# A change to a kernel

A Trainium2 kernel in raw Bass. Each change is traced through the code before it is run; then its result is given, and at the end why.

## The inputs

The reference program's inputs, by name, type and shape:

~~~text
x: float32 [1250, 1024]
src: int32 [20000]
dst: int32 [20000]
L0_gnn_W_self0: float32 [1024, 1024]
L0_gnn_W_neigh0: float32 [1024, 1024]
L0_gnn_b0: float32 [1024]
L0_gnn_W_self1: float32 [1024, 1024]
L0_gnn_W_neigh1: float32 [1024, 1024]
L0_gnn_b1: float32 [1024]
L0_mix_Wq: float32 [1024, 1024]
L0_mix_bq: float32 [1024]
L0_mix_Wk: float32 [1024, 1024]
L0_mix_bk: float32 [1024]
L0_mix_Wv: float32 [1024, 1024]
L0_mix_bv: float32 [1024]
L0_mix_Wo: float32 [1024, 1024]
L0_mix_bo: float32 [1024]
L0_ffn_w1: float32 [4096, 1024]
L0_ffn_w2: float32 [1024, 4096]
~~~

## The kernel

This version passes the check below. Parts that the changes do not touch are left out, as marked.

~~~python
from contextlib import ExitStack
import concourse.bass as bass
from concourse import mybir
F32, F16, F8, I32 = mybir.dt.float32, mybir.dt.float16, mybir.dt.float8e4, mybir.dt.int32
ACT = mybir.ActivationFunctionType
ALU = mybir.AluOpType
AXX = mybir.AxisListType.X
RMAX = bass.bass_isa.ReduceOp.max
P = 128
N = 1250
NT = -(-N // P)
NP_ = NT * P
D = 1024
KC = D // P
# ... lines 15 to 19 left out
BANK = 512
QUAD = 4
GS = 32
NG = NP_ // GS
GW = NT * GS
# ... lines 25 to 29 left out
X_SCALE = 2.0 ** 10
# ... lines 31 to 41 left out
NB = NG + 1
LO_UNIT = 256
PARTS = [1] * 4 + [2] * 10 + [3] * 5 + [2]
WK, WV, WQ, WO, WN0, WS0, WN1, WS1 = range(8)
NORM_AT = {1: 6 * BANK, 2: 7 * BANK, 3: 2 * BANK, 4: 2 * BANK, 5: 6 * BANK, 6: 6 * BANK}
MEAN_AT = 6 * BANK
DEG_AT = 7 * BANK
M_BANK = {5: 4, 6: 2, 7: 6}
def gps_kernel(nc, x, src_cols, dst_cols, dst_rows, Wself0, Wneigh0, b0, Wself1, Wneigh1, b1,
               Wq, bq_cols, Wk, bk, Wv, bv, Wo, bo, w_all, w1t, w2t, out):
    ctx = ExitStack()
    with ctx:
        def sb(name, shape, dt):
            return ctx.enter_context(nc.sbuf_tensor(name, shape, dt))
        named = {}
        def S(name):
            if name not in named:
                named[name] = ctx.enter_context(nc.semaphore(name))
            return named[name]
        XH = sb("XH", [P, 2, KC, NP_], F16)
        Zb = sb("Zb", [P, 2 * NT * D], F16)
        S0 = sb("S0", [P, 2 * KC * D], F16)
        S1 = sb("S1", [P, 2 * KC * D], F16)
        AT = sb("AT", [P, NT * NP_], F16)
        STREAM = sb("STREAM", [P, 4, D], F32)
        SPLIT = sb("SPLIT", [P, 2, D], F32)
# ... lines 68 to 74 stand in the diff
        iota_s = sb("iota_s", [P, P], F16)
        ones = sb("ones", [P, P], F32)
        key_m = sb("key_m", [P, ECP], F32)
        key_s = sb("key_s", [P, ECP], F32)
        bnd = sb("bnd", [P, NB], I32)
        NPW = sb("NPW", [P, 8, KC], F32)
        MW = sb("MW", [P, 2, HC], F32)
        st = sb("st", [P, 12], F32)
        mv = sb("mv", [P, 2], F32)
        AM = sb("AM", [P, 4], F32)
        widths = dict(
            magic=1, eps=1, first=NG, chunk1=2, chunk_left=2,
            ln_std=1, ln_rstd=1, p=8, s=8, sq0=1, sq1=1, norm_kv0=1, norm_kv1=1, a_kv0=1, a_kv1=1, c_kv0=1, c_kv1=1,
            sq_q=2, norm_q=2, sq5=5, norm5=5, bq=KC, bq2=KC, bqs=KC, a_q=1, c_q=1, kv_sq=1, norm_m=1, a_m=1,
            c_u=1, inv=1, tmp=1,
# ... lines 90 to 96 left out
        cols = sb("cols", [P, n_cols], F32)
        def col(name):
            return cols[:, first_col[name]:first_col[name] + widths[name]]
        def at(name, i):
            return cols[:, bass.ds(i + first_col[name], 1)]
# ... lines 102 to 109 stand in the diff
        raw = S0[:, :].bitcast(F32).rearrange("p (k n) -> p k n", k=KC)
        Wv_tail = Zb[:, 2 * KC * D:2 * KC * D + 4 * D].bitcast(F32).rearrange("p (k n) -> p k n", k=2)
        Wo_raw = S1[:, :].bitcast(F32).rearrange("p (k n) -> p k n", k=KC)
        qT = Zb[:, :].rearrange("p (h k n) -> p h k n", h=2, k=KC)
        Z = Zb[:, :].rearrange("p (h t n) -> p h t n", h=2, t=NT)
        stream16 = STREAM[:, :, :].rearrange("p a n -> p (a n)").bitcast(F16)
        n_hots = RING * QUAD
        hot_m = stream16[:, 0:n_hots * GW].rearrange("p (r n) -> p r n", r=n_hots)
        hot_s = stream16[:, n_hots * GW:n_hots * (GW + P)].rearrange("p (r n) -> p r n", r=n_hots)
        kv = AT[:, 0:8 * D].rearrange("p (r q n) -> p r q n", r=2, q=4)
        b_kv = AT[:, 8 * D:12 * D].bitcast(F32).rearrange("p (a n) -> p a n", a=2)
# ... lines 121 to 128 left out
        b_out = TMP[:, 1, :]
        u_out = HL[:, :, :, :].rearrange("p a b n -> p a (b n)").bitcast(F32)
        x1_in = AT[:, 0:4 * D].bitcast(F32).rearrange("p (r n) -> p r n", r=2)
        y_out = AT[:, 4 * D:8 * D].bitcast(F32).rearrange("p (r n) -> p r n", r=2)
        w1q = S0[:, :].bitcast(F8)[:, 0:KC * HID].rearrange("p (k n) -> p k n", k=KC)
# ... lines 134 to 140 left out
        x2T = XH[:, 0, :, :]
        x2_tile = SPLIT[:, 1, :].bitcast(F16).rearrange("p (r k n) -> p r k n", r=2, k=KC)
# ... lines 143 to 148 left out
        wq_d = [nc.dram_tensor(f"w{w + 1}q_scratch", (P, HC * D // 2), F16, kind="Internal").ap() for w in range(2)]
        def Wv_raw(kc):
            return STREAM[:, kc, :] if kc < 4 else SPLIT[:, kc - 4, :] if kc < 6 else Wv_tail[:, kc - 6, :]
        def wait(eng, name, count):
            if not isinstance(count, int) or count > 0:
                eng.wait_ge(S(name), count)
# ... lines 155 to 158 left out
        def tile_of(t):
            return bass.ds(t * P, P)
        def count_bank(g):
            return 2 + 4 * (g % 2) + (g // 2) % 2
        def parts_of(tile):
            return range(sum(PARTS[:tile]), sum(PARTS[:tile + 1]))
# ... lines 165 to 175 stand in the diff
        w_flat = [w1t.rearrange("r (q n) -> (r q) n", n=D), w2t]
        NPW_all = NPW[:, :, :].rearrange("p w k -> p (w k)")
        def quant_src(w, i, j):
# ... lines 179 to 181 left out
        def steps(eng, a, b, body):
            assert (b - a) % 2 == 0
            with eng.Fori(0, (b - a) // 2) as pair:
                for j in range(2):
                    body(pair * 2 + (a + j), j)
        def pairs(eng, a, b, body):
            with eng.Fori(a // 2, b // 2) as pair:
# ... lines 189 to 193 left out
        def _(sp):
            def load_x(t, slot):
                sp.dma_start(XIN[:, slot, :], rows(x, t)).then_inc(S(f"x_in{slot}"), 16)
            def load_split(dram, kc, slot, idx):
# ... lines 198 to 203 stand in the diff
                    load_x(1, 1)
            sp.dma_start(b_kv[:, 0, :], bk.partition_broadcast(P)).then_inc(S("bk_in"), 16)
            for kc in range(KC):
                sp.dma_start(Wv_raw(kc), Wv[kc * P:(kc + 1) * P, :]).then_inc(S(f"wv_in{kc // 2}"), 16)
            sp.wait_ge(S("ln_xn"), 1)
            load_x(2, 0)
            sp.dma_start(b_kv[:, 1, :], bv.partition_broadcast(P)).then_inc(S("bv_in"), 16)
            sp.dma_start(col("bq"), bq_cols).then_inc(S("bq_in"), 16)
            def kv_loads(t, j, first=False, split=False, more=True):
                if more:
                    sp.wait_ge(S("ln_xn"), t + 1)
                    load_x(t + 2, 1 - j)
                if split:
                    for n in range(2):
                        kc = 2 * (t - 4) + n
                        load_split(Wq, kc, n, KC * WQ + kc)
                for n in range(NORMS + KV_MEANS):
# ... lines 221 to 223 left out
                    wait(sp, "stream_used", (NORMS + KV_MEANS) * (t - 1) + n - 3)
# ... lines 225 to 240 left out
            sp.wait_ge(S("kv_ps"), NT)
# ... lines 242 to 245 left out
            sp.dma_start(TMP[:, 1, :], bo.partition_broadcast(P)).then_inc(S("b_out_in"), 16)
            def mean_loads(w, first, last):
                with sp.Fori(first // 4, last // 4) as i:
                    for j in range(4):
                        mean_load(w, 4 * i + j, j)
            sp.wait_ge(S("ln_xn"), NT)
# ... lines 252 to 255 left out
            for t in range(2):
                load_split(Wneigh0, t, t, 24 + t)
            def late_mean(k):
                sp.wait_ge(S("stream_used"), k + (8 * NORMS + U_FIRST))
                sp.dma_start(TMP[:, 0, :], rows(w_flat[1], k + (U_FIRST - HC))).then_inc(S("mean_in"), 16)
            def u_moves(t, j, split=True, x_too=True):
                late_mean(t)
                if split:
                    load_split(Wneigh0, t, j, 24 + t)
                sp.wait_ge(S("u"), t + 1)
                sp.dma_start(rows(u_d, t), u_out[:, j, :]).then_inc(S(f"u_out{j}"), 16)
                if x_too:
                    load_x(t + 2, j)
# ... lines 269 to 280 stand in the diff
                for n in range(4):
                    c = 32 * w + 4 * t + n
                    sp.wait_ge(S("quantized"), c + 1)
                    sp.dma_start(wq_d[w][:, bass.ds((4 * t + n) * (D // 2), D // 2)],
                                 q8_of[w][0][:, n % 2, :].bitcast(F16))\
# ... lines 286 to 291 left out
            load_split(Wneigh1, 0, 0, 40)
            def h_moves(t, j, more=True):
                if more:
                    load_split(Wneigh1, t + 1, 1 - j, 40 + 1 + t)
                quant_moves(0, t, j, more)
            steps(sp, 0, 6, h_moves)
            h_moves(6, 0)
            h_moves(7, 1, False)
            for t in range(2):
                sp.wait_ge(S(f"u_out{t}"), 16 * NT // 2)
# ... lines 302 to 312 left out
            sp.dma_start(S0[:, :], wq_d[0]).then_inc(S("w1q_in"), 16)
            sp.wait_ge(S("split_lo"), 56)
            def x1_moves(t, j, quant=True, more=True):
# ... lines 316 to 320 left out
                sp.dma_start(rows(x1_d, t), TMP[:, 1, :]).then_inc(S("x1_out"), 16)
# ... lines 322 to 344 left out
        def _(pool):
            nc.gpsimd.memset(ident[:, :], 0.0).then_inc(S("ident0"), 1)
            pool.wait_ge(S("ident0"), 1)
            nc.gpsimd.affine_select(out=ident[:, :], in_=ident[:, :], compare_op=ALU.not_equal, fill=1.0, base=0,
                                    pattern=[[-1, P]], channel_multiplier=1).then_inc(S("ident"), 1)
            nc.gpsimd.memset(zero[:, :], 0.0).then_inc(S("fills"), 1)
            nc.gpsimd.memset(ones[:, :], 1.0).then_inc(S("fills"), 1)
# ... lines 352 to 358 left out
            nc.gpsimd.iota(iota_m[:, :], [[1, GW]], base=0, channel_multiplier=0,
                           allow_small_or_imprecise_dtypes=True).then_inc(S("iotas"), 1)
            nc.gpsimd.iota(iota_s[:, :], [[1, P]], base=0, channel_multiplier=0,
                           allow_small_or_imprecise_dtypes=True).then_inc(S("iotas"), 1)
            nc.gpsimd.memset(one16[:, :], 1.0).then_inc(S("iotas"), 1)
# ... lines 364 to 367 left out
            pool.wait_ge(S("k_ps"), NT)
            nc.gpsimd.memset(qT[:, :, :, N:NP_], 0.0).then_inc(S("pad0"), 1)
            def x2_pool(t, j):
                pool.wait_ge(*x2T_in(t, j))
                wait(pool, "f1_ps", 8 * (t - 1))
                nc.gpsimd.tensor_copy(x2_tile[:, j, :, :], x2T[:, :, tile_of(t)]).then_inc(S("x2_tile"), 1)
# ... lines 374 to 376 left out
            steps(pool, 2, NT, x2_pool)
        @block.scalar
        def _(act):
            A = nc.scalar.activation
            def ln_std(t):
                act.wait_ge(S("ln_mv"), t + 1)
# ... lines 383 to 389 stand in the diff
                for h in range(2):
# ... lines 391 to 398 stand in the diff
                turn_rows(t, j)
            def norm(name, n, count):
                act.wait_ge(S("norm_ps"), count)
                A(col(name), ps[:, NORM_AT[count]:NORM_AT[count] + n], ACT.Sqrt).then_inc(S("norm"), 1)
            def split(dst, src, scale):
                A(dst, src, ACT.Copy, scale=scale).then_inc(S("split_hi"), 1)
            def split_chunk(dst, kc, slot, idx, scale):
                act.wait_ge(S(f"split_in{slot}"), 8 * (idx - KC * WQ - slot) + 16)
                alone(act)
                split(dst[:, kc, 0, :], SPLIT[:, slot, :], scale)
            def square(n, kc):
                if n == 0:
                    act.wait_ge(S(f"wk_in{kc}"), 16)
                else:
                    act.wait_ge(S(f"wv_in{kc // 2}"), 32)
                wait(act, "squared", 8 * n + kc - 3)
                A(kv[:, 1, kc % 4, :], Wv_raw(kc) if n else raw[:, kc, :], ACT.Square,
                  accum_out=NPW[:, n, kc:kc + 1]).then_inc(S("squared"), 1)
            def k_hi(t, j):
                act.wait_ge(S("k_t"), t + 1)
                A(kv[:, j, 0, :], TMP[:, 1, :], ACT.Relu).then_inc(S("k_hi"), 1)
            def v_hi(t, j):
# ... lines 421 to 457 stand in the diff
                        split_chunk(Wq_s, kc, n, KC * WQ + kc, at("s", WQ))
                if norms:
                    for n in range(NORMS + KV_MEANS):
                        if ln and n == 2:
                            ln_std(t + 2)
                        if ln and n == 3:
                            ln_hi(t + 2, j)
                        act.wait_ge(S(f"stream_in{n % 4}"), 32 * (t - 1) + 16 * (n // 4) + 16)
                        alone(act)
                        if n < NORMS:
                            total = NPW_all[:, bass.ds(WQ * KC + NORMS * (t - 1) + n, 1)]
                        else:
                            total = MW_all[:, bass.ds(KV_MEANS * (t - 1) + n - NORMS, 1)]
# ... lines 471 to 477 stand in the diff
            act.wait_ge(S("scales"), 3)
            for t in range(4, 8):
                kv_act(t, t % 2, split_too=True)
            kv_act(8, 0, ln=False)
            def add_up(c, slot, count):
                act.wait_ge(S(f"stream_in{slot}"), count)
                alone(act)
                A(STREAM[:, slot, :], STREAM[:, slot, :], ACT.Abs,
# ... lines 486 to 490 left out
            kv_act(9, 1, ln=False, norms=False)
            def q_hi(m, j):
                act.wait_ge(S("q_t"), m + 1)
                alone(act)
                A(qT[:, 0, m, 0:N], q_t[:, j, 0:N], ACT.Relu).then_inc(S("q_hi"), 1)
# ... lines 496 to 498 left out
            def m_hi(p, bank):
                act.wait_ge(S("m_ps"), p + 1)
                alone(act)
                A(M_s[:, p, 0, :], banks(bank), ACT.Copy, scale=col("a_m")).then_inc(S("m_hi"), 1)
# ... lines 503 to 506 left out
            for m in range(3):
                q_hi(m, m % 2)
                if m == 0:
                    act.wait_ge(S("kvT"), 16)
                    A(banks(6), kvT, ACT.Square, accum_out=col("kv_sq")).then_inc(S("kv_sq"), 1)
# ... lines 512 to 523 left out
            def counts_act(tile):
                for part in parts_of(tile):
# ... lines 526 to 529 left out
                    A(AT[:, (g // 4) * NP_:(g // 4 + 1) * NP_].rearrange("p (s n) -> p s n", s=NT)[
                        :, :, (g % 4) * GS:(g % 4 + 1) * GS],
                      ps[:, count_bank(g) * BANK:count_bank(g) * BANK + GW].rearrange("p (s n) -> p s n", s=NT),
                      ACT.Copy).then_inc(S("at"), 1)
            def late_sum(k):
                act.wait_ge(S("mean_in"), 16 * k + 16)
                A(TMP[:, 0, :], TMP[:, 0, :], ACT.Abs,
                  accum_out=MW_all[:, U_FIRST + k:U_FIRST + k + 1]).then_inc(S("stream_used"), 1)
            for t in range(NT):
                if t > 1:
                    split_chunk(weight(S0), t - 2, t % 2, 24 + t - 2, at("s", WN0))
                counts_act(t)
                late_sum(t)
            def z_act(name, t, bank, scale):
# ... lines 544 to 551 stand in the diff
                    z_act("z0", t - 1, 4 * ((t - 1) % 2), Z0_SCALE)
                if t < KC:
                    split_chunk(weight(S1), t, t % 2, 32 + t, at("s", WS0))
# ... lines 555 to 558 left out
            def h_act(t, j, split_too=True, first=False):
                if split_too:
                    split_chunk(weight(S0), t, j, 40 + t, at("s", WN1))
# ... lines 562 to 564 left out
                A(HL[:, j, 0, :], TMP[:, 1, :], ACT.Relu).then_inc(S("h_hi"), 1)
                wait(act, "h_sq", t)
                act.wait_ge(S("h_hi"), t + 1)
                alone(act)
# ... lines 569 to 574 stand in the diff
                h_act(t, t % 2)
            h_act(8, 0, False)
            h_act(9, 1, False)
            norm("norm_h", 1, 6)
            act.wait_ge(S("f_z1"), 1)
            def z1_act(t, j):
                split_chunk(weight(S1), t, j, 48 + t, at("s", WS1))
                z_act("z1", t, 4 * j, col("f_z1"))
            steps(act, 0, 8, z1_act)
            for t in range(8, NT):
                z_act("z1", t, 4 * (t % 2), col("f_z1"))
            def y_std(t):
                act.wait_ge(S("y_mv"), t + 1)
                A(col("y_std"), mv[:, 1:2], ACT.Sqrt, bias=col("eps")).then_inc(S("y_std"), 1)
            def y_round(t):
                act.wait_ge(S("y_sc"), t + 1)
                A(x2n, x2n, ACT.Identity, bias=col("magic"), scale=col("y_sc")).then_inc(S("r_magic"), 1)
            def x2T_act(t, j):
                act.wait_ge(S("r"), t + 1)
                nc.scalar.dma_start_transpose(x2T[:, :, tile_of(t)], r_rows[:, j, :]).then_inc(S(f"turned{j}"), 16)
# ... lines 595 to 600 left out
            def gelu(t, slot, part=range(8)):
                for n in part:
                    act.wait_ge(S("f1_ps"), 8 * t + n + 1)
                    alone(act)
                    A(hid[:, slot, n * BANK:(n + 1) * BANK], banks(n % 4, 1), ACT.Gelu,
                      scale=at("dq1", t)).then_inc(S("gelu"), 1)
            def hid_round(t, slot):
                act.wait_ge(S("g_sc"), t + 1)
                wait(act, "f2_ps", t - 1)
                for n in range(4):
                    piece = hid[:, slot, n * D:(n + 1) * D]
                    A(piece, piece, ACT.Identity, bias=col("magic"), scale=col("g_sc")).then_inc(S("g_magic"), 1)
# ... lines 613 to 637 left out
        def _(dve):
# ... lines 639 to 655 left out
            def ln_stats(t, j):
                dve.wait_ge(S(f"x_in{j}"), 8 * (t - j) + 16)
                wait(dve, "ln_lo", t)
                for n in range(2):
                    V.bn_stats(st[:, 6 * n:6 * n + 6], XIN[:, j, n * 512:(n + 1) * 512]).then_inc(S("ln_stats"), 1)
                dve.wait_ge(S("ln_stats"), 2 * t + 2)
                alone(dve)
# ... lines 663 to 668 stand in the diff
                                ALU.subtract, ALU.mult).then_inc(S("ln_xn"), 1)
            def ln_lo(t, j):
                dve.wait_ge(S("ln_hi"), t + 1)
# ... lines 672 to 679 stand in the diff
                                       ALU.mult, ALU.subtract).then_inc(S("split_lo"), 1)
            def split_chunk(dst, kc, slot, idx, scale):
                dve.wait_ge(S("split_hi"), idx + 1)
                V.scalar_tensor_tensor(dst[:, kc, 1, :], SPLIT[:, slot, :], scale, dst[:, kc, 0, :],
                                       ALU.mult, ALU.subtract).then_inc(S("split_lo"), 1)
            def weight_scale(n, w):
                dve.wait_ge(S("norm"), n + 1)
                pow2(at("p", w), col("norm_kv" + str(n)))
                link(V.reciprocal(at("s", w), at("p", w)))
                V.tensor_scalar(at("s", w), at("s", w), W_SCALE, None, ALU.mult).then_inc(S("scales"), 1)
                dve.wait_ge(S("scales"), n + 1)
            def bias_max(n):
                dve.wait_ge(S("bk_in" if n == 0 else "bv_in"), 16)
                link(V.tensor_reduce(col("a_kv" + str(n)), b_kv[:, n, :], AXX, ALU.max, apply_absolute_value=True))
            def kv_scale(n, w):
                a, c = col("a_kv" + str(n)), col("c_kv" + str(n))
                link(V.scalar_tensor_tensor(a, at("p", w), 2.0 ** 6, a, ALU.mult, ALU.add))
                range_scale(a, a)
                link(V.tensor_scalar(b_kv[:, n, :], b_kv[:, n, :], a, None, ALU.mult))
                times(c, at("p", w), a, 1.0 / XW)
# ... lines 700 to 717 stand in the diff
                V.tensor_tensor(kv[:, j, 3, :], TMP[:, 1, :], kv[:, j, 2, :],
                                ALU.subtract).then_inc(S("v_lo"), 1)
# ... lines 720 to 726 stand in the diff
            ln_xn(1, 1)
            weight_scale(0, WK)
# ... lines 729 to 755 stand in the diff
                        split_chunk(Wq_s, kc, n, KC * WQ + kc, at("s", WQ))
                if ln:
                    ln_stats(t + 2, j)
                    ln_xn(t + 2, j)
                    ln_lo(t + 2, j)
                v_dve(t, j)
            def other_scales(count, ws, norms):
                dve.wait_ge(S("norm"), count)
                pw, sw = col("p")[:, ws], col("s")[:, ws]
                pow2(pw, norms)
# ... lines 766 to 772 stand in the diff
            dve.wait_ge(S("stream_used"), KC + KV_MEANS)
            V.tensor_reduce(col("sq_q")[:, 0:1], NPW[:, WQ, :], AXX, ALU.add).then_inc(S("sq"), 1)
            kv_dve(3, 1)
            other_scales(3, slice(WQ, WQ + 1), col("norm_q")[:, 0:1])
            link(V.scalar_tensor_tensor(col("a_q"), at("p", WQ), 2.0 ** 6, col("norm_q")[:, 1:2],
                                        ALU.mult, ALU.add))
            range_scale(col("a_q"), col("a_q"))
            times(col("c_q"), at("p", WQ), col("a_q"), 1.0 / XW)
            V.tensor_scalar(col("bqs"), col("bq"), col("a_q"), None, ALU.mult).then_inc(S("c_q"), 1)
            dve.wait_ge(S("c_q"), 1)
            steps(dve, 4, 8, lambda t, j: kv_dve(t, j, split_too=True))
            kv_dve(8, 0, ln=False)
            dve.wait_ge(S("stream_used"), 8 * (NORMS + KV_MEANS))
            V.tensor_reduce(col("sq5"), NPW[:, WO:, :], AXX, ALU.add).then_inc(S("sq"), 1)
            kv_dve(9, 1, ln=False)
            other_scales(4, slice(WO, WS1 + 1), col("norm5"))
            def q_dve(m, j):
                dve.wait_ge(S("q_ps"), m + 1)
                wait(dve, "q_lo", m - 1)
                V.tensor_scalar(q_t[:, j, 0:N], banks(3 * j, cut=N), col("c_q"), at("bqs", m),
                                ALU.mult, ALU.add).then_inc(S("q_t"), 1)
                dve.wait_ge(S("q_hi"), m + 1)
                V.scalar_tensor_tensor(qT[:, 1, m, 0:N], q_t[:, j, 0:N], 0.0, qT[:, 0, m, 0:N],
                                       ALU.max, ALU.subtract).then_inc(S("q_lo"), 1)
            q_dve(0, 0)
            dve.wait_ge(S("kv_ps"), NT)
            dve.wait_ge(S("kvT0"), 1)
            for p in range(KC):
                for h in range(2):
                    r = slice(DH * h, DH * h + DH)
                    c = P * p + DH * h
                    V.tensor_copy(kvT[r, c:c + DH], ps[r, 6 * BANK + c:6 * BANK + c + DH]).then_inc(S("kvT"), 1)
# ... lines 805 to 820 left out
                link(V.tensor_scalar(a, col("first"), blk[:, 2 + g:3 + g], None, ALU.is_le))
                link(V.tensor_scalar(b, col("first"), blk[:, g:g + 1], None, ALU.is_ge))
# ... lines 823 to 836 left out
            both, cut, more = blk[:, 96:96 + NB], blk[:, 144:145], blk[:, 145:146]
# ... lines 838 to 861 left out
            def m_dve(p, bank):
                dve.wait_ge(S("m_hi"), p + 1)
                V.scalar_tensor_tensor(M_s[:, p, 1, :], banks(bank), col("a_m"), M_s[:, p, 0, :],
                                       ALU.mult, ALU.subtract).then_inc(S("m_lo"), 1)
# ... lines 866 to 897 left out
            dve.wait_ge(S("iotas"), 3)
# ... lines 899 to 905 left out
            def u_out_dve(t, j, first=False):
                dve.wait_ge(S("u_ps"), t + 1)
                dve.wait_ge(S(f"x_in{j}"), 80 + 8 * (t - j) + 16)
                if not first:
                    dve.wait_ge(S(f"u_out{j}"), 8 * (t - j))
# ... lines 911 to 913 left out
                V.tensor_tensor(u_out[:, j, :], u_out[:, j, :], b_out, ALU.add).then_inc(S("u"), 1)
# ... lines 915 to 927 left out
            def z_dve(name, t, bank, scale):
                dve.wait_ge(S(name + "_hi"), t + 1)
                V.scalar_tensor_tensor(Z[:, 1, t, :], banks(bank), scale, Z[:, 0, t, :],
                                       ALU.mult, ALU.subtract).then_inc(S(name + "_lo"), 1)
# ... lines 932 to 960 left out
            link(V.scalar_tensor_tensor(a, at("p", WS0), 2.0 ** 6, a, ALU.mult, ALU.add))
            link(V.scalar_tensor_tensor(a, at("p", WN0), 2.0 ** 6, a, ALU.mult, ALU.add))
            range_scale(a, a)
            link(V.tensor_scalar(b0s, b0s, a, None, ALU.mult))
            times(col("c_h"), at("p", WS0), a, 1.0 / XW)
            times(col("tmp"), at("p", WN0), a, 1.0 / (XW * Z0_SCALE))
            times(col("deg_h"), deg, col("tmp"))
            def quantize(w, t, n, first=False):
                q8, above = q8_of[w]
                dve.wait_ge(S(f"stream_in{n}"), stream_base[n] + 128 * w + 16 * t + 16)
                wait(dve, "quantized", 32 * w + 4 * t + n)
# ... lines 972 to 976 left out
                    dve.wait_ge(S(f"q8_out{n % 2}"), 256 * w + 32 * t + 16 * (n // 2))
                alone(dve)
                V.scalar_tensor_tensor(q8[:, n % 2, :], STREAM[:, n, :], col("nthr")[:, w:w + 1], above,
# ... lines 980 to 986 stand in the diff
                wait(dve, "h_lo", t)
# ... lines 988 to 993 stand in the diff
                dve.wait_ge(S("h_t1"), t + 1)
                V.scalar_tensor_tensor(TMP[:, 1, :], banks(2), col("c_h"), TMP[:, 0, :],
                                       ALU.mult, ALU.add).then_inc(S("h_t2"), 1)
                dve.wait_ge(S("h_hi"), t + 1)
                V.scalar_tensor_tensor(HL[:, j, 1, :], TMP[:, 1, :], 0.0, HL[:, j, 0, :],
                                       ALU.max, ALU.subtract).then_inc(S("h_lo"), 1)
            h_dve(0, 0, first=True, bank=4)
            h_dve(1, 1)
            steps(dve, 2, 8, h_dve)
# ... lines 1003 to 1013 left out
            times(col("c_x"), at("p", WS1), col("inv"), 1.0 / W_SCALE)
            times(col("tmp"), at("p", WN1), col("inv"), 1.0 / W_SCALE)
            link(V.reciprocal(col("inv"), f))
            times(col("tmp"), col("tmp"), col("inv"))
            times(col("deg_x"), deg, col("tmp"))
# ... lines 1019 to 1024 left out
            def x1_dve(t, j, quant=True, first=False, early=False, bank=0):
# ... lines 1026 to 1030 left out
                wait(dve, "r", t)
# ... lines 1032 to 1043 left out
                for n in range(2):
                    V.bn_stats(st[:, 6 * n:6 * n + 6], TMP[:, 1, n * 512:(n + 1) * 512]).then_inc(S("y_stats"), 1)
# ... lines 1046 to 1051 left out
                V.tensor_scalar(x2n, TMP[:, 1, :], mv[:, 0:1], col("y_rstd"),
                                ALU.subtract, ALU.mult).then_inc(S("x2n"), 1)
# ... lines 1054 to 1077 left out
            def hid_scale(t, slot):
                wait(dve, "g_sc", t)
                wait(dve, "y", t - 1)
# ... lines 1081 to 1116 left out
            steps(dve, 4, 8, ffn_dve)
# ... lines 1118 to 1121 left out
        def _(pe):
            mm = nc.tensor.matmul
            pe.sem_inc(S("free"), RING)
            def product(acc, left, right, ready=None, halves="split", between={}):
                passes = ((0, 0), (0, 1), (1, 0)) if ready is None else ((0, 0), (1, 0), (0, 1))
                for kc in range(KC):
                    if kc in between:
                        between[kc]()
                    for i, (l, r) in enumerate(passes):
                        if ready is not None and i != 1:
                            pe.wait_ge(S(halves + ("_lo" if r else "_hi")), ready + kc + 1)
                        for n in range(2):
                            last = mm(acc[:, n * BANK:(n + 1) * BANK], left(l, kc),
# ... lines 1135 to 1154 stand in the diff
                return lambda kc, r: w[:, kc, r, :]
            def kv_sum(t, j, first=False, last_rows=P):
                pe.wait_ge(S("k_lo"), t + 1)
                pe.wait_ge(S("v_lo"), t + 1)
                for p in range(KC):
                    c = slice(P * p, P * p + P)
                    for n, (a, b) in enumerate(((2, 0), (2, 1), (3, 0))):
                        last = mm(ps[:, 6 * BANK + P * p:6 * BANK + P * p + P], kv[0:last_rows, j, a, c],
                                  kv[0:last_rows, j, b, c], start=(first and n == 0 and p % 4 == 0),
                                  stop=(last_rows != P and n == 2), skip_group_check=True)
# ... lines 1165 to 1173 stand in the diff
            def v_pe(t, ready=None):
                wait(pe, "v_t", t)
                product(banks(4), of_x(t), of(Wv_s), ready).then_inc(S("v_ps"), 1)
            def kv_pe(t, j):
                k_pe(t, j)
                kv_sum(t - 1, 1 - j)
                v_pe(t)
# ... lines 1181 to 1197 stand in the diff
            k_pe(4, 0)
            kv_sum(3, 1)
            pe.wait_ge(S("norm"), 3)
            v_pe(4)
            kv_pe(5, 1)
            steps(pe, 6, 8, lambda t, j: kv_pe(t, j))
            kv_pe(8, 0)
            k_pe(9, 1)
            kv_sum(8, 0)
            pe.wait_ge(S("sq"), 5)
            total(4, col("sq5"), 5)
            v_pe(9)
            def q_pe(m, j, ready=None):
                wait(pe, "q_t", m - 1)
                mc = bass.ds(m * P, P)
                for kc in range(KC):
                    if ready is not None:
                        pe.wait_ge(S("split_lo"), ready + kc + 1)
                    for l, rs in ((0, (0, 1)), (1, (0,))):
                        for r in rs:
                            for a in range(0, N, BANK):
                                b = min(a + BANK, N)
                                last = mm(ps[:, 3 * j * BANK + a:3 * j * BANK + b], Wq_s[:, kc, l, mc],
                                          XH[:, r, kc, a:b], start=(kc == 0 and l == 0 and r == 0),
                                          stop=(kc == KC - 1 and l == 1))
                last.then_inc(S("q_ps"), 1)
            def m_pe(p, bank):
                for n in range(2):
                    last = mm(ps[:, (bank + n) * BANK:(bank + n + 1) * BANK], kvT[:, p * P:(p + 1) * P],
                              Wo_raw[:, p, n * BANK:(n + 1) * BANK], start=True, stop=True)
                last.then_inc(S("m_ps"), 1)
# ... lines 1229 to 1232 left out
            pe.wait_ge(S("k_t"), NT)
# ... lines 1234 to 1260 left out
            def count_pe(part):
# ... lines 1262 to 1265 left out
                if part != 1:
                    wait(pe, "at", part - 4)
# ... lines 1268 to 1292 left out
            def u_pe(t):
                wait(pe, "u", t - 1)
                product(banks(4 * (t % 2)), lambda l, p: qT[:, l, p, tile_of(t)], of(M_s), 0 if t == 0 else None, "m",
                        counts_between(t, {7: lambda: pe.wait_ge(S("m_lo"), 8)} if t == 0 else {}))\
                    .then_inc(S("u_ps"), 1)
            pe.wait_ge(S("iotas"), 3)
# ... lines 1299 to 1301 left out
            def z0_pe(t):
                wait(pe, "z0_lo", t - 1)
                product(banks(4 * (t % 2)), of_x(t), of(weight(S0)),
                        between=counts_between(NT + t)).then_inc(S("z0_ps"), 1)
# ... lines 1306 to 1311 left out
            def edge_sum(t, name, bank=0):
                for s in range(NT):
                    for r in range(2):
                        for n in range(2):
                            last = mm(banks(bank + n, 1), AT_tile(t, s),
                                      Z[:, r, s, n * BANK:(n + 1) * BANK], start=(s == 0 and r == 0),
                                      stop=(s == NT - 1 and r == 1))
                last.then_inc(S(name), 1)
            def s0_pe(t):
                wait(pe, "h_t2", t)
                product(banks(2), of_x(t), of(weight(S1))).then_inc(S("s0_ps"), 1)
            def h_pe(t, j, first=False):
                if not first:
                    wait(pe, "h_t1", t)
                edge_sum(t, "g0_ps")
                s0_pe(t)
            def deg_pe():
                for t in range(NT):
                    for s in range(NT):
                        last = mm(ps[:, DEG_AT + 2 * t:DEG_AT + 2 * t + 2], AT_tile(t, s), one16[:, :],
                                  start=(t == 0 and s == 0), stop=(s == NT - 1), skip_group_check=True)
                last.then_inc(S("deg_ps"), 1)
            pe.wait_ge(S("split_lo"), 40)
            pe.wait_ge(S("at"), NG)
            s0_pe(0)
            pe.wait_ge(S("sq"), 6)
            mm(ps[:, MEAN_AT:MEAN_AT + 2], ones[:, :], col("w_sum"), start=True, stop=True).then_inc(S("mean_ps"), 1)
# ... lines 1339 to 1344 left out
            def z1_pe(t, j, between={}):
                wait(pe, "z1_lo", t - 1)
                pe.wait_ge(*hT_in(t, j))
                product(banks(4 * j), of_x(t), of(weight(S0)), between=between).then_inc(S("z1_ps"), 1)
# ... lines 1349 to 1357 left out
            def s1_pe(t):
                wait(pe, "x1", t)
                product(banks(2), of_x(t), of(weight(S1))).then_inc(S("s1_ps"), 1)
            def x1_pe(t, j, first=False):
                if not first:
                    wait(pe, "x1_t1", t)
# ... lines 1364 to 1373 left out
            def f1_pe(t, j, between={}):
                pe.wait_ge(S("x2_tile"), t + 1)
                for n in range(8):
                    if n in between:
                        between[n]()
                    if n % 2 == 0:
                        wait(pe, "gelu", 8 * t + n - 2)
                        alone(pe)
                    for kc in range(KC):
                        last = mm(banks(n % 4, 1), x2_tile[:, j, kc, :], w1q[:, kc, n * BANK:(n + 1) * BANK],
                                  start=(kc == 0), stop=(kc == KC - 1))
                    last.then_inc(S("f1_ps"), 1)
            def f2_pe(t, j, n):
# ... lines 1387 to 1389 left out
                for kc in range(8 * n, 8 * n + 8):
                    for h in range(2):
                        last = mm(banks(4 + h, 1), hid_T[:, j, kc, :], w2q[:, kc, h * BANK:(h + 1) * BANK],
                                  start=(kc == 0), stop=(kc == HC - 1))
                return last
            def out_pe(t, j):
                wait(pe, "y", t)
# ... lines 1397 to 1413 left out
def kernel(**inputs):
# ... lines 1415 to 1426 left out
    arrays = dict(
        x=x, src_cols=src.reshape(ECP, P).T, dst_cols=dst.reshape(ECP, P).T, dst_rows=dst_rows,
        Wself0=a["L0_gnn_W_self0"], Wneigh0=a["L0_gnn_W_neigh0"], b0=a["L0_gnn_b0"],
# ... lines 1430 to 1442 left out
~~~

## The check

Each version is built for the chip and then run in the instruction-level simulator with its race detector on. The run must end, and the outputs must be finite and agree with the reference within bounds. A version can fail by a data race, a semaphore race, a deadlock, NaN or inf, wrong values, a read of memory that it has not written, or a refusal by the build. The simulator fills memory that was never written with NaN and refuses most reads of bytes that still belong to an earlier tile.

## Change 1, to the kernel above

~~~diff
--- before.py
+++ after.py
@@ -68,7 +68,7 @@
         XIN = sb("XIN", [P, 2, D], F32)
         TMP = sb("TMP", [P, 2, D], F32)
         HL = sb("HL", [P, 2, 2, D], F16)
-        ident = sb("ident", [P, P], F16)
+        ident = sb("ident", [P, P], F32)
         zero = sb("zero", [P, P], F16)
         one16 = sb("one16", [P, 2], F16)
         iota_m = sb("iota_m", [P, GW], F16)
@@ -102,8 +102,8 @@
         ps = ctx.enter_context(nc.psum_tensor("ps", [P, 8 * BANK], F32))
         def banks(a, n=2, cut=None):
             return ps[:, a * BANK:a * BANK + (cut or n * BANK)]
-        def turned_ps(bank):
-            return ps[:, bank * BANK:(bank + 1) * BANK].bitcast(F16).rearrange("p (k n) -> p k n", n=P)
+        turned_ps = ps[:, 2 * BANK:4 * BANK].rearrange("p (k n) -> p k n", n=P)
+        x0T = TMP[:, 1, :].rearrange("p (k n) -> p k n", n=P)
         def weight(region):
             return region[:, 0:2 * KC * D].rearrange("p (k h n) -> p k h n", k=KC, h=2)
         Wk_s, Wv_s, Wq_s, M_s = weight(Zb), weight(S1), weight(S0), weight(S1)
@@ -165,11 +165,11 @@
         def turned(j, count):
             return S(f"turned{j}"), count
         def xT_in(t, j):
-            return turned(j, 16 * (t - 2 - j) + 32)
+            return turned(j, 16 * (t - 4 + j) + 32)
         def hT_in(t, j):
-            return turned(j, 128 + 16 * (t - j) + 32)
+            return turned(j, 96 + 32 * j + 16 * (t - j) + 32)
         def x2T_in(t, j):
-            return turned(j, 288 + 8 * (t - j) + 16)
+            return turned(j, 256 + 32 * j + 8 * (t - j) + 16)
         def AT_tile(t, s):
             return AT[:, bass.ds(t * NP_ + s * P, P)]
         MW_all = MW[:, :, :].rearrange("p w k -> p (w k)")
@@ -198,6 +198,7 @@
                 sp.wait_ge(S("split_lo"), idx - 1)
                 sp.dma_start(SPLIT[:, slot, :], rows(dram, kc)).then_inc(S(f"split_in{slot}"), 16)
             load_x(0, 0)
+            sp.wait_ge(S("iotas"), 3)
             for kc in range(KC):
                 sp.dma_start(raw[:, kc, :], Wk[kc * P:(kc + 1) * P, :]).then_inc(S(f"wk_in{kc}"), 16)
                 if kc == 5:
@@ -269,12 +270,10 @@
             steps(sp, 0, 2, lambda t, j: u_moves(t, j, split=False))
             steps(sp, 2, 8, u_moves)
             for t in range(8, NT):
+                load_split(Wself0, t - 8, t % 2, 32 + t - 8)
                 u_moves(t, t % 2, False, False)
             late_mean(NT)
             sp.dma_start(XIN[:, 1, :], b0.partition_broadcast(P)).then_inc(S("b0_in"), 16)
-            sp.wait_ge(S("u_ps"), NT)
-            for t in range(2):
-                load_split(Wself0, t, t, 32 + t)
             late_mean(NT + 1)
             steps(sp, 2, 8, lambda t, j: load_split(Wself0, t, j, 32 + t))
             def quant_moves(w, t, j, more=True):
@@ -383,7 +382,7 @@
                 A(col("ln_std"), mv[:, 1:2], ACT.Sqrt, bias=col("eps")).then_inc(S("ln_std"), 1)
             def ln_hi(t, j):
                 act.wait_ge(S("ln_xn"), t + 1)
-                if t > 3:
+                if t > 4:
                     act.wait_ge(*xT_in(t - 2, j))
                 A(HL[:, j, 0, :], TMP[:, 0, :], ACT.Copy, scale=X_SCALE).then_inc(S("ln_hi"), 1)
             def turn_rows(t, j):
@@ -391,8 +390,10 @@
                     nc.scalar.dma_start_transpose(XH[:, h, :, tile_of(t)], HL[:, j, h, :])\
                         .then_inc(S(f"turned{j}"), 16)
             def xT_first(t):
-                act.wait_ge(S("xT_ps"), 2 * t + 1)
-                A(XH[:, 0, :, tile_of(t)], turned_ps(2), ACT.Copy).then_inc(S("xT_hi"), 1)
+                act.wait_ge(S("xT_ps"), t + 1)
+                if t == 0:
+                    A(x0T[:, 0:4, :], turned_ps[:, 0:4, :], ACT.Copy).then_inc(S("x0T"), 1)
+                A(XH[:, 0, :, tile_of(t)], turned_ps, ACT.Copy, scale=X_SCALE).then_inc(S("ln_hi"), 1)
             def xT_act(t, j):
                 act.wait_ge(S("ln_hi"), t + 1)
                 act.wait_ge(S("ln_lo"), t + 1)
@@ -421,37 +422,37 @@
                 act.wait_ge(S("v_t"), t + 1)
                 A(kv[:, j, 2, :], TMP[:, 1, :], ACT.Copy).then_inc(S("v_hi"), 1)
             act.wait_ge(S("eps"), 1)
+            A(col("tmp"), col("eps"), ACT.Sqrt)
             ln_std(0)
             square(0, 0)
-            ln_hi(0, 0)
-            square(0, 1)
-            square(0, 2)
             xT_first(0)
-            for kc in range(3, KC):
+            for kc in range(1, KC):
                 square(0, kc)
             ln_std(1)
             norm("norm_kv0", 1, 1)
             act.wait_ge(S("scales"), 1)
             for kc in range(KC):
+                if kc == 4:
+                    xT_first(1)
                 split(Wk_s[:, kc, 0, :], raw[:, kc, :], at("s", WK))
-                if kc == 3:
-                    ln_hi(1, 1)
-            xT_first(1)
             for kc in range(KC):
                 square(1, kc)
-            ln_std(2)
-            k_hi(0, 0)
+                if kc == 1:
+                    k_hi(0, 0)
+                if kc == 3:
+                    ln_std(2)
+            xT_first(2)
             norm("norm_kv1", 1, 2)
+            k_hi(1, 1)
             act.wait_ge(S("scales"), 2)
             for kc in range(KC):
                 split(Wv_s[:, kc, 0, :], Wv_raw(kc), at("s", WV))
-                if kc == 1:
-                    ln_hi(2, 0)
             v_hi(0, 0)
-            def kv_act(t, j, ln=True, norms=True, split_too=False):
-                if norms:
+            def kv_act(t, j, ln=True, norms=True, split_too=False, first=False):
+                if norms and not first:
                     xT_act(t + 1, 1 - j)
-                k_hi(t, j)
+                if not first:
+                    k_hi(t, j)
                 if split_too:
                     for n in range(2):
                         kc = 2 * (t - 4) + n
@@ -471,7 +472,7 @@
                         A(STREAM[:, n % 4, :], STREAM[:, n % 4, :], ACT.Square if n < NORMS else ACT.Abs,
                           accum_out=total).then_inc(S("stream_used"), 1)
                 v_hi(t, j)
-            kv_act(1, 1)
+            kv_act(1, 1, first=True)
             kv_act(2, 0)
             kv_act(3, 1)
             norm("norm_q", 2, 3)
@@ -544,8 +545,6 @@
                 act.wait_ge(S(name + "_ps"), t + 1)
                 alone(act)
                 A(Z[:, 0, t, :], banks(bank), ACT.Copy, scale=scale).then_inc(S(name + "_hi"), 1)
-            for j in range(2):
-                act.wait_ge(S(f"u_out{j}"), 16 * NT // 2)
             act.wait_ge(S("u_ps"), NT)
             for t in range(NT):
                 if t > 0:
@@ -569,6 +568,8 @@
                 A(banks(4), HL[:, j, 0, :], ACT.Square, accum_out=at("h_sq", t)).then_inc(S("h_sq"), 1)
                 act.wait_ge(S("h_lo"), t + 1)
                 turn_rows(t, j)
+            for j in range(2):
+                act.wait_ge(S(f"u_out{j}"), 16 * NT // 2)
             h_act(0, 0, first=True)
             h_act(1, 1, first=True)
             for t in range(2, 8):
@@ -663,6 +664,8 @@
                 V.bn_aggr(mv[:, :], st[:, :]).then_inc(S("ln_mv"), 1)
             def ln_xn(t, j):
                 dve.wait_ge(S("ln_std"), t + 1)
+                if isinstance(t, int) and 0 < t < 4:
+                    dve.wait_ge(S("xT_ps"), t)
                 V.reciprocal(col("ln_rstd"), col("ln_std")).then_inc(S("ln_rstd"), 1)
                 dve.wait_ge(S("ln_rstd"), t + 1)
                 V.tensor_scalar(TMP[:, 0, :], XIN[:, j, :], mv[:, 0:1], col("ln_rstd"),
@@ -672,8 +675,12 @@
                 V.scalar_tensor_tensor(HL[:, j, 1, :], TMP[:, 0, :], X_SCALE, HL[:, j, 0, :],
                                        ALU.mult, ALU.subtract).then_inc(S("ln_lo"), 1)
             def xT_first(t):
-                dve.wait_ge(S("xT_ps"), 2 * t + 2)
-                V.tensor_copy(XH[:, 1, :, tile_of(t)], turned_ps(3)).then_inc(S("xT_lo"), 1)
+                dve.wait_ge(S("xT_ps"), t + 1)
+                if t == 0:
+                    V.tensor_copy(x0T[:, 4:8, :], turned_ps[:, 4:8, :]).then_inc(S("x0T"), 1)
+                dve.wait_ge(S("ln_hi"), t + 1)
+                V.scalar_tensor_tensor(XH[:, 1, :, tile_of(t)], turned_ps, X_SCALE, XH[:, 0, :, tile_of(t)],
+                                       ALU.mult, ALU.subtract).then_inc(S("ln_lo"), 1)
             def split(dst, src, scale, idx):
                 dve.wait_ge(S("split_hi"), idx + 1)
                 V.scalar_tensor_tensor(dst[:, 1, :], src, scale, dst[:, 0, :],
@@ -700,18 +707,19 @@
             def square_sum(n, w):
                 dve.wait_ge(S("squared"), 8 * (n + 1))
                 V.tensor_reduce(col("sq" + str(n)), NPW[:, w, :], AXX, ALU.add).then_inc(S("sq"), 1)
-            def k_t(t):
+            def k_t(t, scale="c_kv0", after=True):
                 dve.wait_ge(S("k_ps"), t + 1)
-                wait(dve, "v_lo", t)
-                V.scalar_tensor_tensor(TMP[:, 1, :], banks(0), col("c_kv0"), b_kv[:, 0, :],
+                if after:
+                    wait(dve, "v_lo", t)
+                V.scalar_tensor_tensor(TMP[:, 1, :], banks(0), col(scale), b_kv[:, 0, :],
                                        ALU.mult, ALU.add).then_inc(S("k_t"), 1)
             def k_lo(t, j):
                 dve.wait_ge(S("k_hi"), t + 1)
                 V.scalar_tensor_tensor(kv[:, j, 1, :], TMP[:, 1, :], 0.0, kv[:, j, 0, :],
                                        ALU.max, ALU.subtract).then_inc(S("k_lo"), 1)
-            def v_dve(t, j):
+            def v_dve(t, j, early=0):
                 dve.wait_ge(S("v_ps"), t + 1)
-                dve.wait_ge(S("k_lo"), t + 1)
+                dve.wait_ge(S("k_lo"), t + 1 + early)
                 V.scalar_tensor_tensor(TMP[:, 1, :], banks(4), col("c_kv1"), b_kv[:, 1, :],
                                        ALU.mult, ALU.add).then_inc(S("v_t"), 1)
                 dve.wait_ge(S("v_hi"), t + 1)
@@ -720,7 +728,6 @@
             V.memset(col("eps"), EPS_LN).then_inc(S("eps"), 1)
             ln_stats(0, 0)
             ln_xn(0, 0)
-            ln_lo(0, 0)
             xT_first(0)
             ln_stats(1, 1)
             square_sum(0, WK)
@@ -729,27 +736,28 @@
             for kc in range(KC):
                 split(Wk_s[:, kc, :, :], raw[:, kc, :], at("s", WK), kc)
                 if kc == 3:
-                    ln_lo(1, 1)
+                    xT_first(1)
             bias_max(0)
-            xT_first(1)
             kv_scale(0, WK)
-            k_t(0)
+            k_t(0, "a_kv0", False)
             ln_stats(2, 0)
+            k_lo(0, 0)
+            ln_xn(2, 0)
             bias_max(1)
+            xT_first(2)
             square_sum(1, WV)
-            ln_xn(2, 0)
-            k_lo(0, 0)
+            k_t(1, after=False)
             weight_scale(1, WV)
+            k_lo(1, 1)
             for kc in range(KC):
                 split(Wv_s[:, kc, :, :], Wv_raw(kc), at("s", WV), KC + kc)
                 if kc == 1:
                     kv_scale(1, WV)
-                if kc == 2:
-                    ln_lo(2, 0)
-            v_dve(0, 0)
-            def kv_dve(t, j, ln=True, split_too=False):
-                k_t(t)
-                k_lo(t, j)
+            v_dve(0, 0, early=1)
+            def kv_dve(t, j, ln=True, split_too=False, first=False):
+                if not first:
+                    k_t(t)
+                    k_lo(t, j)
                 if split_too:
                     for n in range(2):
                         kc = 2 * (t - 4) + n
@@ -766,7 +774,8 @@
                 link(V.reciprocal(sw, pw))
                 V.tensor_scalar(sw, sw, W_SCALE, None, ALU.mult).then_inc(S("scales"), 1)
                 dve.wait_ge(S("scales"), count)
-            steps(dve, 1, 3, lambda t, j: kv_dve(t, 1 - j))
+            kv_dve(1, 1, first=True)
+            kv_dve(2, 0)
             dve.wait_ge(S("bq_in"), 16)
             link(V.tensor_tensor(col("bq2"), col("bq"), col("bq"), ALU.mult))
             V.tensor_reduce(col("sq_q")[:, 1:2], col("bq2"), AXX, ALU.add).then_inc(S("sq"), 1)
@@ -980,7 +989,6 @@
                                        ALU.is_lt, ALU.subtract, saturate=False).then_inc(S("quantized"), 1)
             def h_dve(t, j, quant=True, first=False, bank=0):
                 if quant:
-                    split_chunk(weight(S0), t, j, 40 + t, at("s", WN1))
                     for n in range(2):
                         quantize(0, t, n, first)
                 dve.wait_ge(S("g0_ps"), t + 1)
@@ -988,6 +996,7 @@
                 V.scalar_tensor_tensor(TMP[:, 0, :], banks(bank), at("deg_h", t), b0s,
                                        ALU.mult, ALU.add).then_inc(S("h_t1"), 1)
                 if quant:
+                    split_chunk(weight(S0), t, j, 40 + t, at("s", WN1))
                     for n in range(2, 4):
                         quantize(0, t, n)
                 dve.wait_ge(S("s0_ps"), t + 1)
@@ -1135,20 +1144,24 @@
                                       right(kc, r)[:, n * BANK:(n + 1) * BANK],
                                       start=(kc == 0 and i == 0), stop=(kc == KC - 1 and i == 2))
                 return last
-            def turn(bank, pieces, n=8):
-                for k in range(n):
-                    last = nc.tensor.transpose(turned_ps(bank)[:, k, :], pieces(k), ident[:, :])
-                return last
             def total(count, src, n):
                 mm(ps[:, NORM_AT[count]:NORM_AT[count] + n], ones[:, :], src, start=True, stop=True)\
                     .then_inc(S("norm_ps"), 1)
-            def xT_first(t, j):
-                wait(pe, "xT_hi", t)
-                wait(pe, "xT_lo", t)
-                pe.wait_ge(S("ln_hi"), t + 1)
-                turn(2, lambda k: HL[:, j, 0, k * P:(k + 1) * P]).then_inc(S("xT_ps"), 1)
-                pe.wait_ge(S("ln_lo"), t + 1)
-                turn(3, lambda k: HL[:, j, 1, k * P:(k + 1) * P]).then_inc(S("xT_ps"), 1)
+            def xT_first(t):
+                wait(pe, "ln_hi", t)
+                wait(pe, "ln_lo", t)
+                pe.wait_ge(S("ln_xn"), t + 1)
+                for k in range(KC):
+                    last = nc.tensor.transpose(turned_ps[:, k, :], TMP[:, 0, k * P:(k + 1) * P], ident[:, :])
+                last.then_inc(S("xT_ps"), 1)
+            def k_first():
+                pe.wait_ge(S("x0T"), 2)
+                for kc in range(KC):
+                    pe.wait_ge(S(f"wk_in{kc}"), 16)
+                    for n in range(2):
+                        last = mm(banks(n, 1), x0T[:, kc, :], raw[:, kc, n * BANK:(n + 1) * BANK],
+                                  start=(kc == 0), stop=(kc == KC - 1))
+                last.then_inc(S("k_ps"), 1)
             def of_x(t):
                 return lambda l, kc: XH[:, l, kc, tile_of(t)]
             def of(w):
@@ -1165,9 +1178,9 @@
                 last.then_inc(S("kv_ps"), 1)
             def k_pe(t, j, ready=None, between={}):
                 wait(pe, "k_t", t)
-                if isinstance(t, int) and t < 2:
-                    pe.wait_ge(S("xT_hi"), t + 1)
-                    pe.wait_ge(S("xT_lo"), t + 1)
+                if isinstance(t, int) and t < 3:
+                    pe.wait_ge(S("ln_hi"), t + 1)
+                    pe.wait_ge(S("ln_lo"), t + 1)
                 else:
                     pe.wait_ge(*xT_in(t, j))
                 product(banks(0), of_x(t), of(Wk_s), ready, between=between).then_inc(S("k_ps"), 1)
@@ -1181,17 +1194,26 @@
             def Wv_total():
                 pe.wait_ge(S("sq"), 2)
                 total(2, col("sq1"), 1)
+            pe.wait_ge(S("fills"), 2)
+            pe.wait_ge(S("iotas"), 3)
+            with pe.Fori(0, 8):
+                for n in range(4):
+                    mm(banks(7, cut=GW), zero[:, :], iota_m[:, :], start=True, stop=True)
             pe.wait_ge(S("ident"), 1)
-            xT_first(0, 0)
-            pe.wait_ge(S("fills"), 2)
+            xT_first(0)
+            k_first()
             pe.wait_ge(S("sq"), 1)
             total(1, col("sq0"), 1)
-            k_pe(0, 0, ready=0, between={4: lambda: xT_first(1, 1)})
-            k_pe(1, 1, between={3: Wv_total})
+            xT_first(1)
+            k_pe(1, 1, ready=0)
+            xT_first(2)
+            Wv_total()
+            k_pe(2, 0)
             v_pe(0, ready=8)
             v_pe(1)
             kv_sum(0, 0, first=True)
-            kv_pe(2, 0)
+            kv_sum(1, 1)
+            v_pe(2)
             kv_pe(3, 1)
             pe.wait_ge(S("sq"), 4)
             total(3, col("sq_q"), 2)
~~~

### Trace

1. The hunks in order.
- `ident` goes from F16 to F32.
- `turned_ps` becomes one F32 view of banks 2 and 3; `x0T` is a new view of `TMP[:, 1, :]`.
- The `turned` counts change in `xT_in`, `hT_in` and `x2T_in`.
- SP waits `iotas` 3 before the Wk loads; the first two `Wself0` loads move into the loop t = 8, 9.
- ACT: the `ln_hi` guard becomes t > 4; `xT_first` reads banks 2 and 3, writes `x0T[:, 0:4]` and XH, and increments `x0T` and `ln_hi`; a new Sqrt into `col("tmp")`; the prologue is reordered; the `u_out` waits move to before `h_act`.
- DVE: `ln_xn` waits `xT_ps`; `xT_first` writes `x0T[:, 4:8]` and XH low; `k_t` and `v_dve` get new arguments; the prologue is reordered; `split_chunk` moves inside `h_dve`.
- PE: F32 transposes, `k_first` into banks 0 and 1, filler matmuls into bank 7, new order of k and v products.

2. Operands. The transpose takes F32 `TMP` and F32 `ident` into an F32 PSUM view, 128 columns each. `k_first` multiplies F32 `x0T` by F32 `raw`, 512 columns a bank. The filler matmul has GW = 320 columns and F16 operands; `zero` and `iota_m` are covered by `fills` 2 and `iotas` 3. All fit their engines.

3. `turned` counts. Tiles 0 to 2 now go through PE. `kv_act(1, first=True)` skips `xT_act(2)`, so `turned0` gets tiles 4, 6, 8 (96) and `turned1` gets 3, 5, 7, 9 (128). `xT_in(3, 1)` = 32, `xT_in(4, 0)` = 32, `xT_in(9, 1)` = 128, `xT_in(8, 0)` = 96. `hT_in(0, 0)` = 96 + 32 and `hT_in(1, 1)` = 128 + 32. After five h tiles a slot holds 256 or 288, the bases in `x2T_in`. The counts agree. `ln_hi(4, 0)` needs no wait, since it is now the first writer of `HL[:, 0]`; `ln_hi(5, 1)` waits `turned1` 32, the turn of tile 3.

4. Banks 2 and 3 at t = 0. PE increments `xT_ps` on the last transpose. Both readers wait on `xT_ps` 1. ACT first reads `turned_ps[:, 0:4, :]`, 512 F32 values, bank 2. DVE reads `turned_ps[:, 4:8, :]`, bank 3. These two are on different banks.

5. The next ACT instruction is `A(XH[:, 0, :, tile_of(t)], turned_ps, ACT.Copy, scale=X_SCALE)`, which reads banks 2 and 3 on all 128 partitions. Is it ordered against the DVE copy out of bank 3? Between the two ACT instructions there is no wait; `x0T` is waited on only by PE in `k_first`. The DVE's `dve.wait_ge(S("ln_hi"), t + 1)` stands after its `tensor_copy`, so it orders only the later `scalar_tensor_tensor`. ACT's earlier waits (`eps`, `ln_mv`, `wk_in0`, `xT_ps`) all concern work before the DVE copy. The Trainium skill, "PSUM — Partial Sum Buffer", states that two engines on one bank and quadrant at once collide, a ScalarE read against a VectorE read included. Nothing orders the ACT read of bank 3 with the DVE read of bank 3: a bank conflict on tile 0. In time the DVE copy may well finish before ACT reaches bank 3, but no semaphore makes it so. For t = 1, 2 the DVE read follows `ln_hi`, so only tile 0 has it.

6. `TMP[:, 0]`. PE reads it after `ln_xn` t + 1; `ln_xn(1)`, `(2)`, `(3)` wait `xT_ps` 1, 2, 3 before overwriting. PE's `xT_first(t)` waits `ln_hi` t and `ln_lo` t before rewriting banks 2 and 3; ACT and DVE both raise those on their last read. Closed.

7. `TMP[:, 1]`. `k_t(0)` overwrites `x0T` after `k_ps` 1, the last matmul of `k_first`; matmuls complete in program order. `k_t(1, after=False)` overwrites what `k_lo(0, 0)` read. `k_lo(0)` waited `k_hi` 1, so the ACT read is done. Against the DVE read: `ln_xn(2)` waits `ln_rstd` 3, raised by a later instruction on the same strict FIFO queue, so it is covered only through that. `v_dve(0, early=1)` waits `k_lo` 2 explicitly; `v_dve(1)` overwrites after `v_lo` of tile 0 with only `k_lo` 2 named, and `link` and `ln_lo` waits in between. These same-engine places are a possible, later finding.

8. Scale of tile 0. `k_first` gives unscaled x times Wk. After `kv_scale`, `a_kv0` is the range scale and the bias was multiplied by it, so `a * (x W) + a * b` matches the other tiles if XW is X_SCALE times W_SCALE; that line is left out.

9. `kv[:, 1, kc % 4]` is scratch for `square`. `k_hi(1, 1)` writes `kv[:, 1, 0]` after `k_t` 2; DVE issues `k_t(1)` after `square_sum(1)`, which waited `squared` 16. That wait orders the writes.

10. Does the prologue block? PE: `xT_first(1)` needs `ln_xn` 2, which needs `ln_std(1)` on ACT after the squares, and `total(1)` comes first. ACT splits kc 0 to 3, then `xT_first(1)` waits `xT_ps` 2, available. `k_pe(1, ready=0)` waits `split_lo` up to 8. `k_t(0)` needs `k_ps` 1, done. `xT_first(2)` on PE needs `ln_xn` 3, which needs `ln_std(2)` after `square(1, 3)` and `ln_stats(2)` after `k_t(0)`; both are reachable. `Wv_total` needs `sq` 2, after DVE `xT_first(2)`, after ACT `xT_first(2)`, after `xT_ps` 3. `k_pe(2)` waits `k_t` 2, issued after `square_sum(1)`. `v_pe(0, ready=8)` follows the Wv splits. `v_pe(2)` waits `v_t` 2 from `kv_dve(1)`, which needs `ln_std(3)` and `x_in1` from SP, behind `ln_xn` 2. No cycle shows.

11. Bank 7. The filler matmuls are on PE, before `total(2)` on the same bank, with no reader. `kv_sum(first=True)` into banks 6 and 7 follows `v_pe(0)`, which waited on splits that follow `norm_kv1`. Ordered.

12. The new Sqrt reads `eps` after `eps` 1 and writes `col("tmp")` with no increment. The first printed DVE write of `tmp` is far later, behind many ACT increments on an in-order queue; the helpers `times` and `pow2` are left out.

13. Later hunks. `load_split` at idx 32 waits `split_lo` 31, at idx 33 waits 32; these come from the `Wneigh0` splits, idx 24 to 31, whose DVE lines are left out. ACT still waits `u_ps` NT before it writes `weight(S1)` over `M_s`. The `u_out` waits guard HL, and `h_act` is its first ACT writer after them in the printed lines, so the move holds. In `h_dve` the split waits `split_hi` from `h_act(t)`, whose first action it is; no cycle.

14. Weighing. The counts, values and progress of the prologue hold in the printed lines. The unordered pair of step 5, the DVE `tensor_copy` of `turned_ps[:, 4:8, :]` and the ACT copy of the whole `turned_ps`, is unordered on every schedule and comes on the first tile. It ranks above the same-engine overwrites of `TMP[:, 1]` in step 7. The forecast is a data race, reported as a conflict on PSUM bank 3; a pass remains possible if the two reads miss each other.

Verdict before the run: it fails with a data race (chance of passing: 40 in 100).

### Result

The version failed with a data race.

~~~text
PsumBankConflict: PSUM bank conflict (core 0): Activation READ(ps) and the earlier DVE READ(ps) both use PSUM bank 3, partitions 0-31, and nothing orders them: the earlier instruction is DVE instruction #7 and engine Activation is only synchronized with DVE instructions through #6.
Prior Instruction I-2582 : DVE TensorCopy wait:S[xT_ps]>=1 out=[dt.float32@TMP_set+1536:[[2048, 128], [1, 512]]] in=[dt.float32@ps_set+1536:[[4096, 128], [1, 512]]]  update:S[x0T]++1
Current Instruction I-1282 : ACT Activation out=[dt.float16@XH_set:[[20480, 128], [1280, 8], [1, 128]]] in=[dt.float32@ps_set+1024:[[4096, 128], [1, 1024]], 0, 1024, 0] func=ActivationFunctionType.Copy  update:S[ln_hi]++1
~~~

## Trying a fix

Step 5 found this fault. Activation I-1282 is the full `turned_ps` copy, and DVE I-2582 is DVE instruction #7, the bank 3 copy that raises `x0T`. The repair must make ACT wait for both `x0T` increments before its full-width read; tiles 1 and 2 already have the order.

~~~diff
--- before.py
+++ after.py
@@ -394,4 +394,5 @@
                 if t == 0:
                     A(x0T[:, 0:4, :], turned_ps[:, 0:4, :], ACT.Copy).then_inc(S("x0T"), 1)
+                    act.wait_ge(S("x0T"), 2)
                 A(XH[:, 0, :, tile_of(t)], turned_ps, ACT.Copy, scale=X_SCALE).then_inc(S("ln_hi"), 1)
             def xT_act(t, j):
~~~

`x0T` receives one increment from each engine, so a count of 2 includes the DVE copy. That copy waits only for `xT_ps` 1, and ACT raises its own increment before waiting, so no cycle is added. The DVE's second read still waits for `ln_hi`. The main risk is a fault hidden behind the first: a same-engine overwrite of `TMP[:, 1]`, or a line left out of the print. A pass is more likely than not. Chance of passing: 77 in 100.

The patched version failed with a data race.

~~~text
RaceCondition: Single-core race (core 0)
WRITE(AT) without proper synchronization with prior op READ(AT) which is PE instruction #269, but this WRITE is only synchronized with PE instructions through #266.
Prior Instruction I-9921 :  PE Matmult out=[dt.float32@ps_set+3072:[[4096, 128], [1, 128]]] in=[dt.float16@AT_set:[[12800, 128], [1, 128]], dt.float16@AT_set+3072:[[12800, 128], [1, 128]]] start_tensor_calc=False stop_tensor_calc=False tile_size=(128, 128) tile_position=(0, 0) 
Current Instruction I-1397 : ACT Activation wait:S[k_t]>=3 out=[dt.float16@AT_set:[[12800, 128], [1, 1024]]] in=[dt.float32@TMP_set+1024:[[2048, 128], [1, 1024]], 0, 1, 0] func=ActivationFunctionType.Relu  update:S[k_hi]++1
~~~

### A second try, on top of the first

The first fault is gone: the bank conflict is cured and a second fault that it hid shows. The current instruction, I-1397, waits `k_t` 3 and writes AT+0: it is `k_hi(2, 0)` writing `kv[:, 0, 0, :]`. The prior one, I-9921, multiplies AT+0 by AT+3072 into `ps` 3072: pair (3, 0), p = 0, of `kv_sum(0, 0)`. Change 1 moved `k_pe(2, 0)` ahead of that sum, so `k_ps` 3, and `k_t` 3 after it, no longer follow it; `v_lo` 2 reaches PE only up to `v_pe(1)`. PE #269 would be the sum's third matmul and #266 that product's last. `k_hi(t)` must wait `kv_ps` t - 1. This keeps the new PE order, and `k_lo`, behind `k_hi`, inherits it. The v writes of tile 2 follow `v_ps` 3, after both sums.

~~~diff
--- before.py
+++ after.py
@@ -418,4 +418,5 @@
                   accum_out=NPW[:, n, kc:kc + 1]).then_inc(S("squared"), 1)
             def k_hi(t, j):
+                wait(act, "kv_ps", t - 1)
                 act.wait_ge(S("k_t"), t + 1)
                 A(kv[:, j, 0, :], TMP[:, 1, :], ACT.Relu).then_inc(S("k_hi"), 1)
~~~

`kv_ps` rises once per `kv_sum`, so t - 1 covers `kv_sum(t - 2)`, the last reader of the slot. For t = 0 and 1 the helper emits no wait. The sum needs `k_lo` and `v_lo` of tile t - 2, which come before `k_hi(t)` in the chain, so no cycle follows. From tile 3 on the order already held. The remaining risk is a third fault further on, in the moved `u_out` waits or `Wself0` loads, or in a left-out line. Chance of passing: 73 in 100.

The patched version passed the check.

The run confirms both waits together; the first try's hunk alone failed, the second's was not run alone, and the patched version was not run on a chip. The patch cures both faults. It gives up the overlap of `k_hi(2, 0)` with `kv_sum(0, 0)` and keeps the new PE order. "`k_hi(t)` must wait `kv_ps` t - 1" is too wide: only t = 2 lacks the order. From t = 3 on, `k_t` already implies that count, so those waits add no order.

## Why change 1 failed

First fault: the rule is in the Trainium skill, "PSUM — Partial Sum Buffer": two engines may not access one bank and quadrant at once, read against read included. Before the change ACT read only `turned_ps(2)` and DVE only `turned_ps(3)`, so each reader's own wait on `xT_ps` was enough.

Second fault: a slot of `kv` may be overwritten only after its last reader has finished, and a count protects it only where its increment follows that read. Before the change `kv_sum(0, 0)` stood ahead of `k_pe(2, 0)` in the PE queue, so `k_ps` 3 carried that order to `k_hi(2, 0)` through `k_t` 3.

By that page a chip is harmed by the first fault when the reads overlap: `PSUM_COLLISION`, status 1004, mostly wrong data read (not run on a chip).

The trace in hindsight. Step 5 decided the first failure, naming the pair and bank 3 as the first message does.

Step 7 is false three times. "Covered only through that": DVE's `xT_ps` 3 wait in `xT_first(2)` also orders it, since PE waited `ln_xn` 3, raised after `k_lo(0, 0)`. "Only `k_lo` 2 named": `v_dve(1)` also waits `v_ps` 2, though that count does not cover `v_lo` of tile 0. "`link` ... in between": no `link` call is printed between `v_dve(0)` and `v_dve(1)`.

The `TMP[:, 1]` overwrites doubted there stand unchanged in the patched version, and the simulator accepted them. Step 14's doubt that the reads might "miss each other" is settled: the message objects that nothing orders them. Steps 8, 12 and 13 rested partly on left-out lines.

No step checked `k_hi(2, 0)` against `kv_sum(0, 0)`, the race that the second run reported. Step 9 looked only at `kv[:, 1]`, and step 14 weighed the prologue without this hazard.

To carry over. When a change widens a PSUM read to more banks or adds a second reading engine, list each TensorE, ScalarE and VectorE access by bank and quadrant, and find a chain of waits between every two accesses by different engines to one bank and quadrant. A shared wait on the producer orders neither reader against the other. When a change moves a product ahead of a sum in a queue, check every overwrite that relied on the product's count to come after the sum's reads.
